# A change to a kernel

A Trainium2 kernel in raw Bass. Each change is traced through the code before it is run; then its result is given, and at the end why.

## The inputs

From the reference program:

~~~python
kernel_name = 'mk_gps_d2_gnn_r32_6c3144'
~~~

The reference program's inputs, by name, type and shape:

~~~text
x: float32 [3125, 256]
src: int32 [50000]
dst: int32 [50000]
edge_weight: float32 [50000]
L0_gnn_Ws: float32 [4, 256, 64]
L0_gnn_bs: float32 [4, 64]
L0_gnn_aw: float32 [4, 129]
L0_gnn_ab: float32 [4]
L0_mix_W_qkv: float32 [256, 768]
L0_mix_b_qkv: float32 [768]
L0_mix_W_out: float32 [256, 256]
L0_mix_b_out: float32 [256]
L0_ffn_gate_w: float32 [256, 16]
L0_ffn_gate_b: float32 [16]
L0_ffn_w1: float32 [16, 256, 512]
L0_ffn_b1: float32 [16, 512]
L0_ffn_w2: float32 [16, 512, 256]
L0_ffn_b2: float32 [16, 256]
L0_ffn_gamma: float32 [256]
L0_ffn_beta: float32 [256]
L1_gnn_W: float32 [256, 256]
L1_gnn_att_src: float32 [4, 64]
L1_gnn_att_dst: float32 [4, 64]
L1_gnn_bias: float32 [256]
L1_mix_w_norm1: float32 [256]
L1_mix_w_qkv: float32 [256, 768]
L1_mix_w_out: float32 [256, 256]
L1_mix_b_out: float32 [256]
L1_mix_w_norm2: float32 [256]
L1_ffn_Wr: float32 [256, 8]
L1_ffn_br: float32 [8]
L1_ffn_W1: float32 [8, 256, 512]
L1_ffn_b1: float32 [8, 512]
L1_ffn_W2: float32 [8, 512, 256]
L1_ffn_b2: float32 [8, 256]
L1_ffn_gamma: float32 [256]
L1_ffn_beta: float32 [256]
~~~

## The kernel

This version passes the check below. Parts that the changes do not touch are left out, as marked.

~~~python
from contextlib import ExitStack
import concourse.bass as bass
from concourse import mybir
F32 = mybir.dt.float32
I32 = mybir.dt.int32
U32 = mybir.dt.uint32
BF16 = mybir.dt.bfloat16
ALU = mybir.AluOpType
ACT = mybir.ActivationFunctionType
AX = mybir.AxisListType.X
P = 128
NN = 3125
# ... lines 13 to 62 left out
class Order:
# ... lines 64 to 77 left out
    def leave(self, count):
        assert self.n - self.start == self.per, (self.n - self.start, self.per)
        self.n, self.off = self.start + self.per * count, None
# ... lines 81 to 169 left out
def scatter_records(pool, to, row, record, s_scat, begin, end, s_rows=None, groups=(), stops=()):
    starts = [g.start for g in groups]
    for t in range(begin, end):
        run = t // RUN
        if t in starts:
            pool.wait_ge(s_rows, starts.index(t) + 1)
# ... lines 176 to 202 left out
def scatters_landed(pool, s_scat, count):
    for half in range(2):
        pool.wait_ge(s_scat[half], 16 * sum(t // RUN % 2 == half for t in range(count)))
# ... lines 206 to 226 left out
def stage_project0(nc, a, k):
    with ExitStack() as ctx:
# ... lines 229 to 319 left out
        s_rows = m.sem("rows_known")
# ... lines 321 to 389 left out
        def _(pool):
# ... lines 391 to 414 left out
            scatter_records(pool, k["sorted0"], row0, record0, s_scat, 0, EC, s_rows, SLOT_GROUPS, stops)
# ... lines 416 to 460 left out
        def _(dve):
# ... lines 462 to 520 left out
            for n, g in enumerate(SLOT_GROUPS):
# ... lines 522 to 530 left out
                nc.vector.tensor_copy(row0[:, g], running[:, 0, g]).then_inc(s_rows, 1)
# ... lines 532 to 657 left out
            pe.wait_ge(s_pad, 2)
            pe.wait_ge(s_w, 16 * 10)
            mm(ps_kv[:].rearrange("p a d -> p (a d)"), zrow[:, 0:P], w[:, 0, 0:2 * D], start=True, stop=False, skip_group_check=True)
            mm(ps_cn[:].rearrange("p a d -> p (a d)"), zrow[:, 0:P], w[:, 0, 0:2 * DC], start=True, stop=False, skip_group_check=True)
            def turn_xn(t):
                wait_alone(pe, s_xn, t + 1)
                for c in range(DC):
                    last = nc.tensor.transpose(ps_T[:, c, 0:NP], xn[:, c * P:(c + 1) * P], k["ident"][0:NP, 0:NP])
                last.then_inc(s_xT, 1)
            def project(t):
                wait_alone(pe, s_xTs, t + 1)
                if t:
                    wait_alone(pe, s_feat, t)
                for ps, at in ((ps_qk[0:NP, :], w[:, :, 0:2 * D]), (ps_vf[0:NP, :], w[:, :, 2 * D:]),
                                   (ps_a[0:NP].rearrange("p j h -> p (j h)"), wa[:].rearrange("p c j h -> p c (j h)"))):
                    for c in range(DC):
                        last = mm(ps, xT[:, c, :], at[:, c], start=c == 0, stop=c == DC - 1)
                last.then_inc(s_proj, 1)
            def add_kv(t):
                wait_alone(pe, s_k4, t + 1)
                for c in range(DC):
                    mm(ps_kv[:, c, :], k2[:, c * P:(c + 1) * P], v[:, bass.ds(t, 1), :].rearrange("p a d -> p (a d)"), start=False, stop=False,
                       skip_group_check=True)
                for c in range(DC):
                    last = mm(ps_cn[:, c, :], k4[:, c * P:(c + 1) * P], k["one"][0:NP, 0:2], start=False, stop=False,
                              skip_group_check=True)
                last.then_inc(s_kv, 1)
            pe.sem_inc(s_kv, 1)
            pe.wait_ge(s_cnt, 2)
            mm(ps_rank[:, 0, :], k["before"][:], cnt[:], start=True, stop=True)
            mm(ps_rank[:, 1, :], k["one"][:], cnt[:], start=True, stop=True).then_inc(s_base, 1)
            turn_starts(nc, pe, start, ps_vf, ps_qk, reached, k["ident"], k["one"], G1_BINS, G1_N, s_col, s_row, 1)
            for t in range(2):
                turn_xn(t)
                project(t)
            for t in range(1, TN - 1):
                turn_xn(t + 1)
                add_kv(t - 1)
                project(t + 1)
            add_kv(TN - 2)
            add_kv(TN - 1)
            mm(ps_kv[:].rearrange("p a d -> p (a d)"), zrow[:, 0:P], w[:, 0, 0:2 * D], start=False, stop=True, skip_group_check=True)
            mm(ps_cn[:].rearrange("p a d -> p (a d)"), zrow[:, 0:P], w[:, 0, 0:2 * DC], start=False, stop=True,
               skip_group_check=True).then_inc(s_kvd, 1)
            pe.wait_ge(s_kvs, 2)
            pT = ps_T[:].rearrange("p a d -> p (a d)").rearrange("p (b e) -> p b e", b=DC)
            for c in range(DC):
                for b in range(DC):
                    last = nc.tensor.transpose(pT[:, b, c * P:(c + 1) * P], kv[:, c, b * P:(b + 1) * P], k["ident"][:])
            last.then_inc(s_kvT, 1)
            pe.wait_ge(s_kvTs, 1)
            for c in range(DC):
                for b in range(DC):
                    last = mm(ps_mix[:, c, :], kvT[:, b, c * P:(c + 1) * P], wout[:, b, :], start=b == 0, stop=b == DC - 1)
            last.then_inc(s_kw, 1)
            pe.wait_ge(s_kws, 1)
            pe.sem_inc(s_mix, 1)
            def turn_qv(t):
                if t >= 2:
                    pe.wait_ge(s_qvTs, t - 1)
                for j, rows in enumerate((q2, v)):
                    for c in range(DC):
                        last = nc.tensor.transpose(turned[t % 2][:, j * DC + c, 0:NP], rows[:, t, c * P:(c + 1) * P], k["ident"][0:NP, 0:NP])
                last.then_inc(s_qvT, 1)
            def mix(t):
                pe.wait_ge(s_qvTs, t + 1)
                pe.wait_ge(s_mixd, max(t, 1))
                for j in range(2):
                    for c in range(DC):
                        last = mm(mixed[t % 2][0:NP, j, :], qvT[:, t % 2, j * DC + c, :], (kw if j == 0 else wout)[:, c, :], start=c == 0,
                                  stop=c == DC - 1)
                last.then_inc(s_mix, 1)
            pe.wait_ge(s_k4, TN)
            pe.wait_ge(s_feat, TN)
            turn_qv(0)
            for t in range(TN):
                if t + 1 < TN:
                    turn_qv(t + 1)
                mix(t)
def stage_edges0(nc, a, k):
# ... lines 738 to 743 stand in the diff
        awb = m.sb("awb", [P, H, 2 * HD + 1])
        abb = m.sb("abb", [P, H])
        const = m.sb("const", [P, G0_TILES, H])
        index = rec[:, 0:G0_TILES, 0].bitcast(I32)
        rows = m.sb("rows", [P, 2 * RING, ROW])
        hot = m.sb("hot", [P, 2 * RING, NP])
        hotT = m.sb("hotT", [NP, 2, 2, P], BF16)
        score = m.sb("score", [P, 2, 2, H])
        state = m.sb("state", [NP, RING, ROW])
        acc = k["acc0"]
        GROUPS = G0_N + 8
        bins = m.sb("bins", [1, GROUPS])
        same = m.sb("same", [NP, GROUPS])
        pick = m.sb("pick", [G0_BINS, GROUPS])
        turned = m.sb("turned", [G0_BINS, H, NP])
        source = m.sb("source", [NP, GROUPS, H])
        source3 = m.sb("source3", [NP, GROUPS, PARTS, H], BF16)
        identb = m.sb("identb", [P, P], BF16)
        ps_T = [ctx.enter_context(nc.psum_tensor(f"e0_ps_T{i}", [P, 2, 512], BF16)) for i in range(2)]
        ps_A = m.banks("ps_A", 4)
        ps_E = [ps_A[:, n, ROW:ROW + 2 * PARTS * H].rearrange("p (a x) -> p a x", a=2) for n in range(4)]
        WIDE = G1_N + 1
        digits = m.sb("digits", [P, 7, PLANE_EDGES])
        lane, edge, high, low, key, slot, tile = [digits[:, n, :] for n in range(7)]
        tiles = m.sb("tiles", [P, WIDE])
        steps = m.sb("steps", [P, 2, WIDE + 1], BF16)
        marks = m.sb("marks", [P, 2, 2, P], BF16)
        s_in = m.sem("in")
        s_w1 = m.sem("expert_weights")
        s_const = m.sem("const_ready")
        s_bin = m.sem("blocks_spread")
        s_turn = m.sem("source_scores_turned")
        s_turnk = m.sem("source_scores_turned_kept")
        s_pick = m.sem("picks_ready")
        s_src = m.sem("source_scores_picked")
        s_srck = m.sem("source_parts_ready")
        s_keep = m.sem("sums_kept")
        s_a = m.sem("scalar_steps")
        s_idx = m.sem("index_staged")
        s_rows = [m.sem(f"rows{i}") for i in range(RING)]
        s_hot = m.sem("one_hot")
        s_T = m.sem("one_hot_T")
        s_Tk = m.sem("one_hot_T_kept")
        s_E = m.sem("source_scores")
        s_sc = m.sem("scores")
        s_w = m.sem("weights")
        s_wm = m.sem("weighted_rows")
        s_agg = m.sem("added_up")
        s_acc = m.sem("accumulated")
        s_v = m.sem("vector_steps")
        s_place = m.sem("place_steps")
        s_blank = m.sem("blank_operands")
        s_digits = m.sem("digits_ready")
        s_mark = m.sem("lane_marks")
        s_step = m.sem("tile_steps")
        s_col = m.sem("column_room")
        block = ctx.enter_context(nc.Block(no_gpsimd_drain=True))
        def column(i, q):
            return i * (RING // 2) + (q // 2 - RING // 2)
        def before_end(s):
            return not isinstance(s, int) or s < G0_N
        def placing(i, q, odd):
            return i is not None and not isinstance(i, int) and q % 2 == odd
        @block.sync
        def _(sp):
            sp.dma_start(rec[:, 0:G0_TILES, :].rearrange("p t f -> p (t f)"),
                         k["sorted0"][0:P * G0_TILES, :].rearrange("(p t) f -> p (t f)", p=P)).then_inc(s_in, 16)
            sp.dma_start(awb[:].rearrange("p h o -> p (h o)"),
                         a["L0_gnn_aw"].rearrange("h o -> (h o)").partition_broadcast(P)).then_inc(s_in, 16)
            sp.dma_start(abb[:], a["L0_gnn_ab"].partition_broadcast(P)).then_inc(s_in, 16)
            for e in range(E0):
                load_weight(sp, k["w1"][:, e], a["L0_ffn_w1"][e], s_w1)
            sp.wait_ge(s_w1, 16 * E0)
        @block.gpsimd
        def _(pool):
            pool.wait_ge(s_idx, 1)
# ... lines 820 to 825 stand in the diff
                        in_offset=bass.IndirectOffsetOnAxis(ap=rec[:, s * 2 + j, 0:1].bitcast(U32), axis=0)
                    ).then_inc(s_rows[s % RING], 16)
        def turns(eng, step, tail=()):
            for q in range(RING):
                step(q, q, 0)
            with eng.Fori(1, G0_N // RING) as i:
                for q in range(RING):
                    step(i * RING + q, q, i)
            for s in range(G0_N // RING * RING, G0_N):
                step(s, s % RING, s // RING)
            for s in tail:
                step(G0_N + s, (G0_N + s) % RING, None)
        @block.vector
        def _(dve):
            o = Order(dve, s_v)
            def one_hot(s, q):
                for j in range(2):
                    last = nc.vector.tensor_scalar(hot[:, q * 2 + j, :], k["iota"][:, 0:NP],
                                                   rec[:, bass.ds(s * 2 + j, 1), 1:2].rearrange("p a b -> p (a b)"), None, ALU.is_equal)
                last.then_inc(s_hot, 1)
            def scores(s, q, i):
                sc = score[:, q % 2]
                wait_alone(dve, s_E, s + 1)
                o.done(nc.vector.tensor_reduce(sc, ps_E[(q - 3) % 4].rearrange("p a (c h) -> p a h c", c=PARTS), AX, ALU.add))
                o.settle()
                o.done(nc.vector.tensor_tensor(sc, sc, const[:, bass.ds(s * 2, 2), :], ALU.add))
                dve.wait_ge(s_rows[q], i * 32 + 32)
                o.settle()
                nc.vector.tensor_tensor(sc, sc, rows[:, q * 2:q * 2 + 2, D:], ALU.add).then_inc(s_sc, 1)
            def weigh(s, q):
                r = rows[:, q * 2:q * 2 + 2, 0:D].rearrange("p a (h c) -> p a h c", h=H)
                w = rows[:, q * 2:q * 2 + 2, D:].unsqueeze(3)
                dve.wait_ge(s_w, s + 1)
                nc.vector.tensor_tensor(r, r, spread(w, P, 2, H, HD), ALU.mult).then_inc(s_wm, 1)
            def accumulate(s, q):
                before = state[:, (q - 1) % RING, :]
                if not (isinstance(s, int) and s == 0):
                    dve.wait_ge(s_acc, s)
                wait_alone(dve, s_keep, s + 1)
                dve.wait_ge(s_agg, s + 1)
                nc.vector.scalar_tensor_tensor(state[:, q, :], before, same[:, bass.ds(s, 1)], ps_A[0:NP, q % 4, 0:ROW],
                                               ALU.mult, ALU.add).then_inc(s_acc, 1)
            def mark(c, q):
                wait_alone(dve, s_col, c + 1)
                at = bass.ds(c, 1)
                for n, digit in enumerate((high, low)):
                    last = v.tensor_scalar(marks[:, q // 2 % 2, n, :], k["iota"][:], lane[:, at], digit[:, at], ALU.is_equal, ALU.mult)
                last.then_inc(s_mark, 1)
            v = nc.vector
            v.memset(marks[:], 0.0).then_inc(s_blank, 1)
            v.memset(steps[:], 0.0).then_inc(s_blank, 1)
            dve.wait_ge(s_in, 48)
            v.tensor_copy(index, rec[:, 0:G0_TILES, 0]).then_inc(s_idx, 1)
            o.done(v.memset(state[:, RING - 1, :], 0.0))
            o.done(v.memset(same[:, 0:1], 0.0))
            v.tensor_copy(identb[:], k["ident"][:]).then_inc(s_pick, 1)
            v.tensor_copy(bins[:], k["bin0"][:]).then_inc(s_pick, 1)
            nc.vector.memset(k["all_sums"], 0.0).then_inc(s_const, 1)
            nc.vector.memset(rec[:, G0_TILES:, :], -1.0).then_inc(s_const, 1)
            for h in range(H):
                nc.vector.tensor_scalar(const[:, :, h], rec[:, 0:G0_TILES, 2], awb[:, h, 2 * HD:], abb[:, h:h + 1],
                                        ALU.mult, ALU.add).then_inc(s_const, 1)
            dve.wait_ge(s_const, 2 + H)
            for s in range(AHEAD):
                one_hot(s, s)
            dve.wait_ge(s_bin, 1)
            spread_bins = ps_A[:, 0, 0:GROUPS]
            v.tensor_scalar(pick[:], spread_bins[0:G0_BINS], k["number"][0:G0_BINS, :], None, ALU.is_equal).then_inc(s_pick, 1)
            o.done(v.tensor_copy(source[:, :, 0], spread_bins[0:NP]))
            o.settle()
            o.done(v.tensor_tensor(same[:, 1:], source[:, 1:, 0], source[:, 0:GROUPS - 1, 0], ALU.is_equal))
            o.settle()
            dve.wait_ge(s_src, 1)
            for h in range(H):
                o.done(v.tensor_copy(source[:, :, h], ps_A[0:NP, 2 + h // 2, h % 2 * GROUPS:(h % 2 + 1) * GROUPS]))
            o.settle()
            for n in range(PARTS):
                o.done(v.tensor_copy(source3[:, :, n, :], source[:]))
                o.settle()
                if n + 1 < PARTS:
# ... lines 906 to 1026 left out
def stage_gate(nc, a, k):
    with ExitStack() as ctx:
# ... lines 1029 to 1041 left out
        which = m.sb("which", [NP, TOPK, TN])
# ... lines 1043 to 1210 left out
        def _(pe):
            pe.wait_ge(s_w, 16 * 3)
            nc.tensor.transpose(ps_b[:, 0:E0 * F0 // P], b1r[:], k["ident"][0:E0 * F0 // P, 0:E0 * F0 // P]).then_inc(s_b, 1)
            def turn(u):
# ... lines 1215 to 1231 left out
            turn(0)
            for u in range(1, NB):
                turn(u)
# ... lines 1235 to 1237 left out
            nc.tensor.matmul(ps_rank[0:NP, 0, :], k["before"][0:NP, 0:NP], cnt[:], start=True, stop=True)
            nc.tensor.matmul(ps_rank[0:NP, 1, :], k["one"][0:NP, 0:NP], cnt[:], start=True, stop=True).then_inc(s_base, 1)
            turn_starts(nc, pe, start, ps_T[:, 0], ps_T[:, 1], reached, k["ident"], k["one"], E0, X_N + 2, s_col, s_row, 0)
def stage_experts(nc, a, k):
    with ExitStack() as ctx:
# ... lines 1243 to 1245 left out
        RING = 4
# ... lines 1247 to 1288 left out
        def turns(eng, step, count=X_N):
            for q in range(RING):
                step(q, q, 0)
            with eng.Fori(1, count // RING - 1) as i:
                for q in range(RING):
                    step(i * RING + q, q, i)
            for q in range(RING):
                step(count - RING + q, q, count // RING - 1)
# ... lines 1297 to 1471 left out
def stage_project1(nc, a, k):
    with ExitStack() as ctx:
# ... lines 1474 to 1793 left out
            v.tensor_reduce(least[:], score[:, :, 0:H].rearrange("p t h -> p h t"), AX, ALU.min).then_inc(s_l, 1)
            dve.wait_ge(s_lT, 1)
            o.done(v.tensor_reduce(least1[:], ps_T[0:H, 0, 0:NP], AX, ALU.min))
            o.settle()
            v.tensor_copy(leastb[:], spread(least1[:], H, P)).then_inc(s_l, 1)
            dve.wait_ge(s_lT, 2)
            o.done(v.tensor_copy(shift[:], ps_T[0:NP, 1, 0:H]))
            o.settle()
            sb = spread(shift[:].unsqueeze(1), NP, TN, H)
            o.done(v.scalar_tensor_tensor(score[:, :, 0:H], score[:, :, 0:H], 1.0, sb, ALU.add, ALU.subtract))
            o.done(v.scalar_tensor_tensor(score[:, :, H:], score[:, :, H:], -1.0, sb, ALU.add, ALU.add))
            o.settle()
            dve.sem_inc(s_sc, 1)
            dve.wait_ge(s_kv, TN + 1)
            dve.wait_ge(s_same, 3)
            heads = same[:].rearrange("p (h d) -> p h d", h=HC)[:, :, 0]
            for c in range(DC):
                o.done(v.tensor_tensor(kvz[:, c, 0:P], kvs_of[c][:, 0:P], same[:], ALU.mult))
                o.done(v.tensor_scalar(kvz[:, c, P:], heads, kvs_of[c][:, P:], None, ALU.mult))
            dve.wait_ge(s_rec, 16)
            nodes = k["rec"][:, 0:G1_N, 0]
            o.done(v.tensor_tensor(nodes, nodes, vacant, ALU.mult))
            o.settle()
            o.done(v.tensor_tensor(nodes, nodes, source, ALU.subtract))
            o.settle()
            o.done(v.tensor_copy(nodes.bitcast(I32), nodes))
        @block.tensor
        def _(pe):
            mm = nc.tensor.matmul
            pe.wait_ge(s_z, 2)
            pe.wait_ge(s_scaled, 1)
            pe.wait_ge(s_wa, 1)
            mm(ps_kv, zrow[:, 0:P], w[:, 0, 0:DC * (P + 1)], start=True, stop=False, skip_group_check=True)
            def state(t):
                pe.wait_ge(s_k, t + 1)
                for c in range(DC):
                    last = mm(kvs_of[c], key[:, t % TB, c * P:(c + 1) * P], val[:, t % TB, c, :], start=False, stop=False, skip_group_check=True)
                last.then_inc(s_kv, 1)
            def turn(u):
                pe.wait_ge(s_xn, u + 1)
                if u:
                    pe.wait_ge(s_qT, u)
                for j, place in enumerate(tile_places(ps_T)):
                    for c in range(DC):
                        last = nc.tensor.transpose(place[:, c, :], rows[:, u * TB + j, c * P:(c + 1) * P], k["ident"][0:NP, 0:NP])
                last.then_inc(s_xT, 1)
            def queries(u):
                pe.wait_ge(s_xTk, u + 1)
                for part, t0, n, bank, at in PIECES:
                    for c in range(DC):
                        last = mm(ps_T[:, bank, at:at + n * NP].rearrange("p (t n) -> p t n", t=n), w[:, c, part * P:(part + 1) * P],
                                  xT[:, t0:t0 + n, c, :], start=c == 0, stop=c == DC - 1)
                last.then_inc(s_q, 1)
            for u in range(NB):
                turn(u)
                if u:
                    state(u * TB - 1)
                queries(u)
                for j, t in enumerate(columns(u)):
                    if t >= 2:
                        pe.wait_ge(s_k, t - 1)
                    for c in range(DC):
                        last = mm(ps_p[0:NP, t % 2, :], xT[:, j, c, :], w[:, c, D:3 * D], start=c == 0, stop=c == DC - 1)
                    last.then_inc(s_qk, 1)
                    if t >= 2:
                        pe.wait_ge(s_vxk, t - 1)
                    for c in range(DC):
                        last = mm(ps_v[0:NP, t % 2, 0:D + 2 * H], xT[:, j, c, :], w[:, c, 3 * D:], start=c == 0, stop=c == DC - 1)
                    last.then_inc(s_vx, 1)
                    if j:
                        state(t - 1)
            state(TN - 1)
            mm(ps_kv, zrow[:, 0:P], w[:, 0, 0:DC * (P + 1)], start=False, stop=True, skip_group_check=True).then_inc(s_kv, 1)
            pe.wait_ge(s_l, 1)
            nc.tensor.transpose(ps_T[0:H, 0, 0:NP], least[:], k["ident"][0:NP, 0:NP]).then_inc(s_lT, 1)
            pe.wait_ge(s_l, 2)
            mm(ps_T[:, 1, 0:H], leastb[:], k["ident"][0:H, 0:H], start=True, stop=True).then_inc(s_lT, 1)
def stage_edges1(nc, a, k):
    with ExitStack() as ctx:
        m = Memory(nc, ctx, "e1")
        TG = 8
        RING = 4
        TURNS = G1_N // TG
        assert (TURNS - 1) % RING == 0
        STEPS = (TURNS - 1) // RING
        SPLIT = 3
        HALF = TG // 2
        PARTS = [slice(0, G1_BINS // 2), slice(G1_BINS // 2, G1_BINS)]
        MIXED = (TN - 1) // 2
        wout, bout, n2, normed, kvz = k["wout_p1"], k["bout_p1"], k["n2"], k["normed"], k["kvz"]
        spare = k["record1"].rearrange("p e f -> p (e f)")
        att = spare[0:NP, 0:D]
        attT = spare[:, D:D + DC * NP].rearrange("p (c n) -> p c n", c=DC)
        q = spare[:, D + DC * NP:D + 2 * DC * NP].rearrange("p (c n) -> p c n", c=DC)
        square = k["row1"].bitcast(F32)[0:NP, 0:D]
        z8 = m.sb("z8", [NP, DC, 4])
        eps6 = m.sb("eps6", [P, 1])
        rec, rms, gbias = k["rec"], k["rms"], k["gbias"]
        GBIAS_FROM = 2 * TN + 3
        rows = m.sb("rows", [P, RING, TG, ROW1])
        nodes = m.sb("nodes", [P, G1_BINS, 2 * H])
        to = m.sb("to", [P, G1_BINS])
        own = m.sb("own", [P, G1_BINS])
        ownrow = k["q_room"][:, 0:G1_BINS * W1].rearrange("p (k w) -> p k w", k=G1_BINS)
        acc = k["sums1"].rearrange("p (b w) -> p b w", b=G1_BINS)
        at = G1_BINS * (W1 + 1)
        state = k["room"][:, at:at + RING * TG * (W1 + 1)].rearrange("p (j q w) -> p j q w", j=RING, q=TG)
        at += RING * TG * (W1 + 1)
        marked, weight = [k["room"][:, at + n * TG * P:at + (n + 1) * TG * P].rearrange("p (q e) -> p q e", q=TG) for n in range(2)]
        at += 2 * TG * P
        hotT = k["room"][:, at:at + TG * P].bitcast(BF16).rearrange("p (j q e) -> p j q e", j=2, q=TG)
        hot4 = k["room"][:, at + TG * P:at + 2 * TG * P].bitcast(BF16).rearrange("p (j q e) -> p j q e", j=2, q=TG)
        turned = m.sb("turned", [G1_BINS, 2, P])
        left = m.sb("left", [P, G1_N])
        pick = left[0:G1_BINS]
        same = m.sb("same", [P, G1_N])
        gap = m.sb("gap", [P, G1_N])
        bins = gap[0:1]
        tos = m.sb("tos", [P, G1_N])
        owns = m.sb("owns", [P, G1_N])
        tops = m.sb("tops", [P, G1_N + 1])
        headsel = m.sb("headsel", [P, H])
        identb = m.sb("identb", [P, P], BF16)
        hot = m.sb("hot", [P, RING, TG, B1], BF16)
        most = m.sb("most", [P, TG])
        z = m.sb("z", [P, 2, TG])
        drop = m.sb("drop", [P, TG])
        scale = m.sb("scale", [P, RING, TG])
        tos3 = m.sb("tos3", [P, SPLIT, G1_N], BF16)
        z3 = m.sb("z3", [P, SPLIT, TG], BF16)
        spreads = m.sb("spreads", [P, TG, 2, SPLIT, H], BF16)
        found = m.sb("found", [P, 2 * TG, H])
        score = m.sb("score", [P, TG, H])
        ex = m.sb("ex", [P, TG, H])
        zend = m.sb("zend", [P, 2, G1_BINS])
        ps_hT1 = m.banks("ps_hT", 1)
        ps_hT = ps_hT1[:, 0, :].bitcast(BF16).rearrange("p (t e) -> p t e", t=TG)
        ps_mT = m.banks("ps_mT", 2)
        ps_S = m.ps("ps_S", [P, 2 * TG, SPLIT * H])
        ps_A2 = m.banks("ps_A", 4)
        ps_num = ps_mT[0:NP, 0, 0:DC * (P + 4)].rearrange("p (c n) -> p c n", c=DC)
        ps_out = ps_mT[0:NP, 1, 0:D]
        ps_attT = ps_hT1[:, 0, 0:DC * NP].rearrange("p (c n) -> p c n", c=DC)
        s_in = m.sem("nodes_in")
        s_own = m.sem("own_rows")
        s_const = m.sem("const_ready")
        s_binT = m.sem("block_scores_turned")
        s_binTk = m.sem("block_scores_turned_kept")
        s_bin = m.sem("blocks_spread")
        s_pick = m.sem("picks_ready")
        s_tos = m.sem("tile_scores")
        s_rows = [m.sem(f"rows{j}") for j in range(RING)]
        s_hot = m.sem("one_hot")
        s_hot4 = m.sem("one_hot_over_heads")
        s_hT = m.sem("one_hot_T")
        s_hTk = m.sem("one_hot_T_kept")
        s_mk = m.sem("marked_scores")
        s_mT = m.sem("marked_T")
        s_spr = m.sem("spreads_ready")
        s_S = m.sem("edge_spreads")
        s_sc = m.sem("scores")
        s_ex = m.sem("exponentials")
        s_wt = m.sem("weights")
        s_scale = m.sem("scales")
        s_agg = m.sem("added_up")
        s_acc = m.sem("accumulated")
        s_keep = m.sem("sums_kept")
        s_end = m.sem("own_differences")
        s_oe = m.sem("own_exponentials")
        s_done = m.sem("averaged")
        s_out = m.sem("written")
        s_q = m.sem("q_staged")
        s_top = m.sem("marked_scores_read")
        s_num = m.sem("mix_numerators")
        s_den = m.sem("mix_denominators")
        s_rz = m.sem("mix_reciprocals")
        s_att = m.sem("mix_rows")
        s_attT = m.sem("mix_rows_turned")
        s_attTk = m.sem("mix_rows_turned_kept")
        s_mix = m.sem("mix_outputs")
        s_h = m.sem("mix_added")
        s_x = m.sem("x_added")
        s_sq = m.sem("mix_squares")
        s_var = m.sem("mix_variance")
        s_v = m.sem("vector_steps")
        block = ctx.enter_context(nc.Block(no_gpsimd_drain=True))
        def turns(eng, step, tail=(), enter=None, leave=None):
            step(0, RING - 1, -1)
            for j in range(RING):
                step(1 + j, j, 0)
            with eng.Fori(1, MIXED) as u:
                if enter:
                    enter(u)
                for j in range(RING):
                    step(u * RING + 1 + j, j, u)
                if leave:
                    leave()
            for u in range(MIXED, STEPS):
                for j in range(RING):
                    step(u * RING + 1 + j, j, u)
            for n in tail:
                step(TURNS + n, n, None)
        def known(i):
            return isinstance(i, int)
        def mixing(i, j, u, odd, even):
            if not known(i):
                (odd if j % 2 == 0 else even)(u * 2 + j // 2)
            elif i % 2:
                odd((i - 1) // 2)
            else:
                even((i - 2) // 2)
        def a_tile(t):
# ... lines 2006 to 2011 stand in the diff
            return t2[:, bass.ds(i * TG + shift, TG)]
        @block.sync
        def _(sp):
            by_lane = k["score1"].rearrange("(n k) c -> n (k c)", n=B1)
            rows_of = k["table1"][0:B1 * G1_BINS, :].rearrange("(n k) d -> n k d", n=B1)
            out_of = k["attended1"].rearrange("(n k) d -> n k d", n=B1)
            for h in range(H):
                sp.dma_start(nodes[h * B1:(h + 1) * B1].rearrange("p k c -> p (k c)"), by_lane).then_inc(s_in, 16)
            sp.wait_ge(s_num, TN)
            for h in range(H):
                sp.dma_start(ownrow[h * B1:(h + 1) * B1], rows_of[:, :, h * W1:(h + 1) * W1]).then_inc(s_own, 16)
            for n, part in enumerate(PARTS):
                sp.wait_ge(s_done, n + 1)
                for h in range(H):
                    sp.dma_start(out_of[:, part, h * HD:(h + 1) * HD], acc[h * B1:(h + 1) * B1, part, 0:HD]).then_inc(s_out, 16)
            sp.wait_ge(s_out, 16 * H * len(PARTS))
        @block.gpsimd
        def _(pool):
            for i in range(TURNS):
                j = (i - 1) % RING
                for q in range(TG):
                    if q == 0 and i >= RING:
                        wait_alone(pool, s_agg, i - RING + 1)
                    if q == TG // 4 and i >= 3:
                        wait_alone(pool, s_S, i - 2)
                    if q == TG // 2 and i >= 2:
# ... lines 2038 to 2043 stand in the diff
                    ).then_inc(s_rows[j], 16)
        @block.vector
        def _(dve):
            o = Order(dve, s_v)
            v = nc.vector
            def by_head(t3):
                return t3.rearrange("p t (h n) -> p t h n", h=H)
            def over_heads(j):
                return spread(hot[:, j].unsqueeze(2), P, TG, H, B1)
            def one_hot(i, j):
                v.tensor_tensor(hot[:, j], spread(k["iota"][:, 0:B1].unsqueeze(1), P, TG, B1),
                                spread(rec[:, bass.ds(i * TG, TG), 1:2], P, TG, B1), ALU.is_equal).then_inc(s_hot, 1)
            def mark(i, j, u):
                dve.wait_ge(s_rows[j], 128 * (u + 1 + (j == RING - 1)))
                dve.wait_ge(s_hot, i + 1)
                v.tensor_tensor(by_head(marked[:]), over_heads(j), spread(rows[:, j, :, H * W1:].unsqueeze(3), P, TG, H, B1),
                                ALU.mult).then_inc(s_mk, 1)
            def scores(i, j):
                sc = score[:]
                wait_alone(dve, s_S, i + 1)
                o.done(v.tensor_reduce(found[:], ps_S.rearrange("p x (c h) -> p x h c", c=SPLIT), AX, ALU.add))
                to_and_top = found[:].rearrange("p (t a) h -> p t a h", a=2)
                o.settle()
                o.done(v.tensor_tensor(sc, rows[:, j, :, H * W1:], to_and_top[:, :, 0], ALU.add))
                o.settle()
                o.done(v.scalar_tensor_tensor(sc, sc, 0.2, sc, ALU.mult, ALU.max))
                o.settle()
                v.tensor_tensor(sc, sc, to_and_top[:, :, 1], ALU.subtract).then_inc(s_sc, 1)
            def ready_to_add(i, j):
                wait_alone(dve, s_scale, i + 1)
                if not (known(i) and i < RING):
                    wait_alone(dve, s_keep, (i - RING + 1) * TG)
                v.tensor_copy(state[:, j, :, W1], tiles_of(tops, i, 1))
                wait_alone(dve, s_agg, i + 1)
            def add_tile(i, j, q):
                before = state[:, j, q - 1, 0:W1] if q else state[:, (j - 1) % RING, TG - 1, 0:W1]
                if not (known(i) and i == 0 and q == 0):
                    dve.wait_ge(s_acc, i * TG + q)
                v.scalar_tensor_tensor(state[:, j, q, 0:W1], before, scale[:, j, q:q + 1], sums_of(j)[:, q // HALF, q % HALF * W1:(q % HALF + 1) * W1],
                                       ALU.mult, ALU.add).then_inc(s_acc, 1)
            def weigh(i, j):
                dve.wait_ge(s_ex, i + 1)
                v.tensor_tensor(by_head(weight[:]), over_heads(j), spread(ex[:].unsqueeze(3), P, TG, H, B1),
                                ALU.mult).then_inc(s_wt, 1)
            def in_head_column(out, parts):
                shape = [P, TG, SPLIT, H]
                return v.tensor_tensor(out, spread(parts.rearrange("p c t -> p t c").unsqueeze(3), *shape),
                                       spread(headsel[:].unsqueeze(1).unsqueeze(1), *shape), ALU.mult)
            def raise_tops(i, add):
                to_i = tiles_of(tos, i)
                o.done(in_head_column(spreads[:, :, 0], tos3[:, :, bass.ds(i * TG, TG)]))
                wait_alone(dve, s_mT, i + 1)
                o.done(v.tensor_reduce(most[:].rearrange("p (b t) -> p b t", b=2),
                                       ps_mT[:].rearrange("p b (t e) -> p b t e", t=HALF), AX, ALU.max))
                add(0)
                o.settle()
                o.done(v.tensor_tensor(most[:], most[:], tiles_of(owns, i), ALU.max))
                add(1)
                o.settle_alone()
                dve.sem_inc(s_top, 1)
                o.done(v.tensor_tensor_scan(tiles_of(tops, i, 1), tiles_of(same, i), most[:], column(tops, i * TG), ALU.mult, ALU.max))
                add(2)
                o.settle()
                o.done(v.tensor_tensor(z[:, 0, :], tiles_of(tops, i), to_i, ALU.add))
                o.done(v.tensor_tensor(z[:, 1, :], tiles_of(tops, i, 1), to_i, ALU.add))
                add(3)
                o.settle()
                o.done(v.scalar_tensor_tensor(z[:], z[:], 0.2, z[:], ALU.mult, ALU.max))
                add(4)
                o.settle()
                o.done(v.tensor_copy(z3[:, 0], z[:, 1, :]))
                o.done(v.tensor_tensor(drop[:], z[:, 0, :], z[:, 1, :], ALU.subtract))
                add(5)
                o.settle()
                o.done(v.tensor_tensor(left[:, 0:TG], z[:, 1, :], z3[:, 0], ALU.subtract))
                o.done(v.tensor_tensor(drop[:], drop[:], tiles_of(gap, i), ALU.min))
                add(6)
                o.settle_alone()
                o.done(v.tensor_copy(z3[:, 1], left[:, 0:TG]))
                add(7)
# ... lines 2124 to 2395 left out
def stage_ffn1(nc, a, k, out):
    with ExitStack() as ctx:
# ... lines 2398 to 2421 left out
        which = m.sb("which", [1, TOPK])
# ... lines 2423 to 2725 left out
        def _(pe):
            mm = nc.tensor.matmul
            one = k["one"]
            def turn(u):
# ... lines 2730 to 2737 left out
            for u in range(NB - 1):
                pe.wait_ge(s_xn, u + 1)
                turn(u)
# ... lines 2741 to 2749 left out
            turn(NB - 1)
# ... lines 2751 to 2866 left out
~~~

## The check

Each version is built for the chip and then run in the instruction-level simulator with its race detector on. The run must end, and the outputs must be finite and agree with the reference within bounds. A version can fail by a data race, a semaphore race, a deadlock, NaN or inf, wrong values, a read of memory that it has not written, or a refusal by the build. The simulator fills memory that was never written with NaN and refuses most reads of bytes that still belong to an earlier tile.

## Change 1, to the kernel above

~~~diff
--- before.py
+++ after.py
@@ -738,6 +738,7 @@
     with ExitStack() as ctx:
         m = Memory(nc, ctx, "e0")
         RING = 8
+        IN_FLIGHT = 2
         PARTS = 3
         AHEAD = 3
         rec = m.sb("rec", [P, G0_TILES + 2 * AHEAD, 4])
@@ -820,6 +821,8 @@
             for s in range(G0_N):
                 if s >= RING:
                     wait_alone(pool, s_agg, s - RING + 1)
+                if s >= IN_FLIGHT:
+                    pool.wait_ge(s_rows[(s - IN_FLIGHT) % RING], 32 * ((s - IN_FLIGHT) // RING + 1))
                 for j in range(2):
                     pool.indirect_dma_start(
                         out=rows[:, s % RING * 2 + j, :], out_offset=None, in_=k["table"],
@@ -2006,6 +2009,8 @@
             return not known(t) or 0 <= t < TN
         def row_of(t3, t):
             return t3[:, bass.ds(t, 1), :].rearrange("p a d -> p (a d)")
+        def landings(turn):
+            return sum(t % RING == turn % RING for t in range(turn))
         def sums_of(j):
             return ps_A2[:, j % 2 * 2:j % 2 * 2 + 2]
         def tiles_of(t2, i, shift=0):
@@ -2038,6 +2043,8 @@
                         wait_alone(pool, s_mT, i - 1)
                     if q == 3 * TG // 4 and i >= 1:
                         wait_alone(pool, s_hT, i)
+                    if q == TG // 2 and i >= 1:
+                        pool.wait_ge(s_rows[(i - 2) % RING], 16 * TG * (landings(i - 1) + 1))
                     pool.indirect_dma_start(
                         out=rows[:, j, q, :], out_offset=None, in_=k["table1"],
                         in_offset=bass.IndirectOffsetOnAxis(ap=rec[:, i * TG + q, 0:1].bitcast(U32), axis=0)
~~~

### Trace

1. The hunks in order.
 - Hunk 1 (stage_edges0): a Python constant `IN_FLIGHT = 2`; no buffer.
 - Hunk 2 (its gpsimd loop): for `s >= 2`, a Pool wait on `s_rows[(s - 2) % 8]` for `32 * ((s - 2) // 8 + 1)`, placed before the two gathers of trip s.
 - Hunk 3 (stage_edges1): a helper `landings(turn)`, which counts earlier turns in the same residue class mod RING = 4.
 - Hunk 4 (its gpsimd loop): at `q == TG // 2` (q = 4) with `i >= 1`, a Pool wait on `s_rows[(i - 2) % RING]` for `16 * TG * (landings(i - 1) + 1)`.
 - No tile, bank, shape, dtype or DMA operand changes.

2. Hunk 2, values. Each trip issues `for j in range(2)` gathers with `.then_inc(s_rows[s % RING], 16)`, so 32 per trip on its slot.
 - s = 2 waits for slot 0 >= 32; trip 0 issued exactly 32.
 - s = 9 waits for slot 7 >= 32 (trip 7, 7 // 8 = 0).
 - s = 10 waits for slot 0 >= 64; trips 0 and 8 give 64.
 - The last trip, s = G0_N - 1, waits for trip G0_N - 3, already issued.
 
 Every threshold equals the sum of all increments issued so far on that semaphore, so each wait is reachable. The vector engine's `dve.wait_ge(s_rows[q], i * 32 + 32)` uses the same numbers.

3. Could other increments meet the wait in hunk 2? Two gathers share one semaphore, and the Trainium skill warns that an intermediate count shared by DMAs in flight does not say which bytes landed. Here only the full count satisfies it: at s = 10, slot 0 has trips 0 and 8 issued, and 64 needs all of both. Trip 16, the next to use slot 0, is issued by Pool after this wait in its own program order. No later increment can fill the sum.

4. Can the added wait in hunk 2 close a cycle? It stands after `wait_alone(pool, s_agg, s - RING + 1)`. It depends only on gathers of trip s - 2, already issued from the same queue, and their completion waits on no semaphore. DMA engines consume their queues without waiting on semaphores, by the Trainium skill. At s = 8 Pool needs `s_agg` >= 1 and trip 6 landed; `s_agg` needs trip 0 weighed, and trips 0 to 7 are issued already. Vector's lookahead is over one-hots (`AHEAD` = 3) from `rec`, not over rows that Pool would now withhold. A delayed trip s still arrives, since trip s - 2 lands unconditionally. The cycle does not exist.

5. Hunk 3, scope. `landings` stands between `row_of` and `sums_of` in the stage body, where `RING` is 4, before the gpsimd block that calls it. `i` comes from Python `range(TURNS)`, so `range(turn)` gets an int. The printed stage binds no other `landings`, and `turn` is only its argument.

6. Hunk 4, slots. Turn i uses `j = (i - 1) % RING`, so turn i - 1 uses `(i - 2) % RING`, the awaited index. Eight gathers of 16 make 128 per turn.
 - i = 1: index -1 % 4 = 3, landings(0) = 0, target 128; turn 0 put 128 on slot 3.
 - i = 2: slot 0, landings(1) = 0, target 128, from turn 1.
 - i = 5: slot 3, landings(4) = 1 (t = 0), target 256, from turns 0 and 4.
 - i = 9: slot 3, landings(8) = 2, target 384, from turns 0, 4 and 8.
 
 Vector's `128 * (u + 1 + (j == RING - 1))` gives 128 for turn 0 (u = -1, j = 3) and 256 for turn 4 (u = 0). The two formulas agree. At the last turn, TURNS - 1, the wait covers TURNS - 2, whose eight gathers were all issued.

7. Is an off-by-one possible from the four gathers of turn i already issued at q = 4? They increment `s_rows[j]`, a neighbouring slot, not `(i - 2) % 4`. The awaited slot next receives increments at turn i + 3, behind this wait in Pool's order. The sum is unambiguous.

8. Deadlock in hunk 4: its neighbours at q = 4 are `wait_alone(pool, s_mT, i - 1)` just before it and the gather after it. The new wait rests on gathers of turn i - 1 alone, issued before it, so no compute engine stands between. The waits on `s_agg`, `s_S` and `s_hT` are unmoved.

9. Do two engines waiting on one semaphore matter? `wait_ge` only reads, and no printed line clears these semaphores. Slot reuse stays guarded by `s_agg` in both loops, as step 4 and the q == 0 line show. The bodies of `wait_alone` and `Memory.sem` are left out and are not guessed at.

10. Weighing: the waits only add order to gathers. The riskiest is the edges1 threshold with its turn-0 offset, closed by `landings(i - 1) + 1` matching the issued total, 128 at i = 1 and 256 at i = 5. The forecast is a pass, with somewhat less gather overlap.

Verdict before the run: it passes the check (chance of passing: 95 in 100).

### Result

The version passed the check.

## Why change 1 passed

A near version failed with a semaphore race:

~~~text
SemaphoreRace: Pool (I-12888) waits for semaphore $113 e1_rows3 >= 16, which can be met by Pool (I-12876) (incremented it to 16) and also by Pool (I-12885) (incremented it to 64): on hardware the wait may pass after either.
~~~

From that version to this one:

~~~diff
--- before.py
+++ after.py
@@ -1878,5 +1878,4 @@
         RING = 4
         TURNS = G1_N // TG
-        IN_FLIGHT = 4
         assert (TURNS - 1) % RING == 0
         STEPS = (TURNS - 1) // RING
@@ -2045,7 +2044,6 @@
                     if q == 3 * TG // 4 and i >= 1:
                         wait_alone(pool, s_hT, i)
-                    if q % 2 == 0 and i * TG + q >= IN_FLIGHT:
-                        turn, count = divmod(i * TG + q - IN_FLIGHT, TG)
-                        pool.wait_ge(s_rows[(turn - 1) % RING], 16 * (TG * landings(turn) + count + 1))
+                    if q == TG // 2 and i >= 1:
+                        pool.wait_ge(s_rows[(i - 2) % RING], 16 * TG * (landings(i - 1) + 1))
                     pool.indirect_dma_start(
                         out=rows[:, j, q, :], out_offset=None, in_=k["table1"],
~~~

The easiest place to break was the added wait in stage_edges1, because the eight gathers of a turn share one semaphore. `pool.wait_ge(s_rows[(i - 2) % RING], 16 * TG * (landings(i - 1) + 1))` asks for everything issued on that slot: 128 at i = 1, and 256 at i = 5 after turns 0 and 4. Only all the gathers together reach that sum. The next turn on the slot, i + 3, is issued later on the same Pool queue. The edges0 wait has the same form: 32 per trip, 64 at s = 10.

The near version waited every second gather for a count part-way through a turn. At i = 0, q = 4 its `divmod` gives turn 0, count 0, so it waits for slot 3 >= 16 while four gathers (q = 0 to 3) may be in flight. The message fits: >= 16 on e1_rows3 can be met by the increment to 16 and also by the one to 64. The two ids are likely the first and fourth gathers.

The rule comes from the message and from the Trainium skill's DMA page: in-flight DMAs that share a semaphore can fill each other's count, so an intermediate value does not say which bytes landed.

The trace in hindsight. The forecast was right. Steps 3 and 7 decided it: each awaited sum equals all increments issued so far on its semaphore, and the slot's next user follows the wait on the same queue. Step 6's targets recount correctly: 128 at i = 1 and i = 2, 256 at i = 5, 384 at i = 9. Step 3 named the very hazard that the near version's message reports, a partial count with several DMAs in flight. Steps 4 and 8 rest partly on `wait_alone`, whose body is left out, as step 9 says; the pass settles for the simulator that no cycle or race arises there. A run on the chip: not run.

To carry over. When a wait is added on a semaphore that several in-flight DMAs increment, check that its threshold equals the sum of the increments it counts, and that every other increment on it is ordered after the wait or after those counted increments.
